# A change to a kernel

A Trainium2 kernel in raw Bass. Each change is traced through the code before it is run; then its result is given, and at the end why.

## The inputs

The reference program's inputs, by name, type and shape:

~~~text
x: float32 [32, 128, 256]
ctx_1024: float32 [32, 128, 256]
fside_BxSxS2_0: float32 [32, 128, 128]
mask_BxS2_ff1: float32 [32, 128]
L0_attn_Wq: float32 [256, 256]
L0_attn_Wk: float32 [256, 256]
L0_attn_Wv: float32 [256, 256]
L0_attn_Wo: float32 [256, 256]
L0_xattn_Wq: float32 [256, 256]
L0_xattn_bq: float32 [256]
L0_xattn_Wk: float32 [256, 256]
L0_xattn_bk: float32 [256]
L0_xattn_Wv: float32 [256, 256]
L0_xattn_bv: float32 [256]
L0_xattn_Wo: float32 [256, 256]
L0_xattn_bo: float32 [256]
L0_ffn_w_gate: float32 [1024, 256]
L0_ffn_w_up: float32 [1024, 256]
L0_ffn_w_down: float32 [256, 1024]
~~~

## The kernel

This version passes the check below. Parts that the changes do not touch are left out, as marked.

~~~python
from contextlib import ExitStack
import numpy as np
import concourse.bass as bass
from concourse import mybir
F32 = mybir.dt.float32
F32R = mybir.dt.float32r
F16 = mybir.dt.float16
BF16 = mybir.dt.bfloat16
ALU = mybir.AluOpType
ACT = mybir.ActivationFunctionType
AXX = mybir.AxisListType.X
P = 128
B, T, D = 32, 128, 256
H, DH = 16, 16
KT = D // P
INNER = 1024
IT = INNER // P
HG = 4
NG = H // HG
VW = DH + 1
SLOTS = 4
PART_OF_SLOT = {"q": (0, 0, 1, 1), "k": (0, 1, 0, 1)}
EPS = 1e-5
SCALE = DH ** -0.5
NEG = -1e30
MAGIC = 1.5 * 2.0 ** 23
QMAX = 127.0
GB = 4
NGRP = B // GB
LOOP_FIRST, LOOP_LAST = 1, B // 4 - 1
class Unit:
    def __init__(self, i, u):
        self.i, self.u = i, u
    def n(self, k=0, times=1):
        return self.i * (4 * times) + (self.u + k) * times
    def half(self, k, times):
        return self.i * (2 * times) + (self.u + k) // 2 * times
    def par(self, k=0):
        return (self.u + k) % 2
    def pair_par(self, k=0):
        return (self.u + k) // 2 % 2
    def has(self, k):
        return not isinstance(self.i, int) or 0 <= 4 * self.i + self.u + k < B
# ... lines 44 to 59 left out
def heads(ap):
    return ap.rearrange("p (h d) -> p h d", d=DH)
def over_heads(ap):
    return ap.unsqueeze(1).to_broadcast([ap.shape[0], HG, ap.shape[1]])
def setup_block(nc, m, a):
    with ExitStack() as ctx:
        def sb(name, shape, dt):
            return ctx.enter_context(nc.sbuf_tensor(name, shape, dt))
        def sem(name):
            return ctx.enter_context(nc.semaphore(name))
# ... lines 70 to 94 left out
        def _(sp):
            for n in ("gate", "up", "down"):
                sp.dma_start(raw[n][:, :].rearrange("p (k n) -> p k n", n=a[n].shape[1]),
                             a[n].rearrange("(k p) n -> p k n", p=P)).then_inc(ffn_loaded, 16)
        @block.scalar
        def _(act):
            for dst, src in loads:
                act.dma_start(dst, src).then_inc(loaded, 16)
            act.wait_ge(loaded, 16 * len(loads))
            nc.scalar.copy(m.ident[:, :], consts[:, 0:P]).then_inc(act_step, 1)
            nc.scalar.copy(m.ident_bf[:, :], consts[:, 0:P]).then_inc(act_step, 1)
            nc.scalar.copy(m.causal[:, :, :], consts[:, P:3 * P].rearrange("p (s t) -> p s t", s=2)).then_inc(act_step, 1)
            nc.scalar.copy(m.head_rows[:, :, :], sel_raw[:, :].rearrange("p (h t) -> p h t", t=P)).then_inc(act_step, 1)
            for n in ("wo1", "wo2"):
                nc.scalar.copy(m.split[n][0][:, :, :], m.wt[n][:, :, :]).then_inc(act_step, 1)
            act.wait_ge(act_step, 6)
        @block.gpsimd
        def _(pool):
            nc.gpsimd.memset(ones[:, :], 1.0).then_inc(ones_set, 1)
            nc.gpsimd.memset(m.minus_half[:, :], -0.5).then_inc(ones_set, 1)
            nc.gpsimd.memset(m.eps_col[:, :], EPS).then_inc(ones_set, 1)
            pool.wait_ge(ones_set, 3)
            for j, n in enumerate(("wo1", "wo2")):
                pool.wait_ge(act_step, 5 + j)
                nc.gpsimd.tensor_tensor(m.split[n][1][:, :, :], m.wt[n][:, :, :], m.split[n][0][:, :, :].bitcast(F32),
                                        ALU.subtract).then_inc(ones_set, 1)
            pool.wait_ge(ones_set, 5)
        @block.tensor
        def _(pe):
            pe.wait_ge(ones_set, 1)
            pe.wait_ge(sizes_done, 3)
            nc.tensor.matmul(m.bank[0][:, 0:3], ones[:, :], sizes[:, :], start=True, stop=True).then_inc(sums_done, 1)
        @block.vector
        def _(dve):
            dve.wait_ge(ffn_loaded, 48)
            for j, n in enumerate(("gate", "up", "down")):
                nc.vector.tensor_reduce(sizes[:, j:j + 1], raw[n][:, :], AXX, ALU.add,
                                        apply_absolute_value=True).then_inc(sizes_done, 1)
            dve.wait_ge(sums_done, 1)
            link(dve, nc.vector.tensor_scalar(m.mean_size[:, :], m.bank[0][:, 0:3], 1.0 / (INNER * D), 1e-5,
                                              ALU.mult, ALU.max), step, 1)
            link(dve, nc.vector.reciprocal(inv[:, :], m.mean_size[:, :]), step, 2)
            for j, n in enumerate(("gate", "up", "down")):
                r = raw[n][:, :]
                link(dve, nc.vector.tensor_scalar(r, r, inv[:, j:j + 1], MAGIC, ALU.mult, ALU.add), step, 3 + 3 * j)
                link(dve, nc.vector.tensor_scalar(r, r, MAGIC, 1.0, ALU.subtract, ALU.min), step, 4 + 3 * j)
                link(dve, nc.vector.tensor_scalar(m.ternary[n][:, :, :].rearrange("p k n -> p (k n)"), r, -1.0, None,
                                                  ALU.max), step, 5 + 3 * j)
            link(dve, nc.vector.tensor_scalar(m.gate_col[:, :], m.mean_size[:, 0:1], 0.5 / QMAX, None, ALU.mult), step, 12)
            link(dve, nc.vector.scalar_tensor_tensor(out=m.prod_col[:, :], in0=m.gate_col[:, :], scalar=1.0 / QMAX,
                                                in1=m.mean_size[:, 1:2], op0=ALU.mult, op1=ALU.mult), step, 13)
            link(dve, nc.vector.tensor_scalar(m.down_col[:, :], m.mean_size[:, 2:3], 1.0 / QMAX, None, ALU.mult), step, 14)
            dve.wait_ge(loaded, 16 * len(loads))
            link(dve, nc.vector.tensor_scalar(m.key_neg[:, :], m.key_neg[:, :], 0.0, NEG, ALU.is_equal, ALU.mult), step, 15)
            link(dve, nc.vector.tensor_scalar(m.key_col[:, :], m.key_col[:, :], 0.0, NEG, ALU.is_equal, ALU.mult), step, 16)
            link(dve, nc.vector.tensor_scalar(m.nan_col[:, :], m.nan_col[:, :], 0.0, 3e38, ALU.is_equal, ALU.mult), step, 17)
            link(dve, nc.vector.tensor_scalar(m.nan_col[:, :], m.nan_col[:, :], 3e38, 0.0, ALU.mult, ALU.mult), step, 18)
            for j in range(2):
                for v in (m.v_self, m.v_cross):
                    nc.vector.memset(v[j][:, :, :, 1, DH], 0.0)
                    nc.vector.memset(v[j][:, :, :, 0, DH], 1.0)
            nc.vector.memset(inv[:, 0:1], 0.0).then_inc(step, 1)
            dve.wait_ge(step, 19)
def projection_block(nc, m, a):
    with ExitStack() as ctx:
        def sb(name, shape, dt):
            return ctx.enter_context(nc.sbuf_tensor(name, shape, dt))
        def sem(name):
            return ctx.enter_context(nc.semaphore(name))
        TOK = GB * T
# ... lines 165 to 178 left out
        t_ps, ht_ready = sem("t_ps"), sem("ht_ready")
# ... lines 180 to 185 left out
        STORES = 8 * 16
# ... lines 187 to 195 left out
        def _(sp):
            def load(i, v):
                j = i * 2 + v
                sp.dma_start(m.x[:, bass.ts(j, GB), :], a["x"][bass.ts(j, GB)].rearrange("b t d -> t b d")).then_inc(x_in[v], 16)
                sp.dma_start(ctx_t[v][:, :, :], a["ctx_t"][:, bass.ts(j, TOK)].rearrange("(k p) t -> p k t", p=P)).then_inc(c_in[v], 16)
            def store(i, v):
                j = i * 2 + v
                sp.wait_ge(q_lo, j * 2 + 2)
                sp.wait_ge(k2_lo, j * 2 + 2)
                sp.wait_ge(k_lo, j * 2 + 2)
                for n in ("q1", "k1", "k2"):
                    for s in range(2):
                        sp.dma_start(m.scratch[n][s, :, bass.ts(j, TOK)].rearrange("(k p) t -> p k t", p=P),
                                     part[n][v][:, s, :, :]).then_inc(stored[v], 16)
                sp.wait_ge(v_lo, j * 2 + 2)
                sp.wait_ge(v2_lo, j * 2 + 2)
                for n, t in (("v1", m.v_self), ("v2", m.v_cross)):
                    sp.dma_start(m.scratch[n][bass.ts(j, GB)].rearrange("b t f -> t b f"),
                                 t[v][:, :, :, :, :].rearrange("p b h s d -> p b (h s d)")).then_inc(stored[v], 16)
            load(0, 0)
            load(0, 1)
            def unit(i, v, _):
                if not isinstance(i, int) or i < NGRP // 2 - 1:
                    sp.wait_ge(k2_ps, i * 4 + 2 * v + 2)
                    load(i + 1, v)
                store(i, v)
            over_groups(sp, unit)
            for v in range(2):
                sp.wait_ge(stored[v], STORES * NGRP // 2)
        @block.tensor
        def _(pe):
            def turn(i, v):
                j = i * 2 + v
                pe.wait_ge(h_ready, j + 1)
                wait(pe, ht_ready, j * 2)
                for k in range(KT):
                    for b in range(GB):
                        last = nc.tensor.transpose(m.bank[6 + k][:, b * T:(b + 1) * T],
                                                   h[v][:, b, k * P:(k + 1) * P], m.ident[:, :])
                    last.then_inc(t_ps, 1)
            def width_major(w, rhs, banks, done):
                for mt in range(KT):
                    for k in range(KT):
                        last = nc.tensor.matmul(m.bank[banks + mt][:, :], m.wt[w][:, k, mt * P:(mt + 1) * P],
                                                rhs[:, k, :], start=(k == 0), stop=(k == KT - 1))
                    last.then_inc(done, 1)
            def token_major(w, lhs, banks, done):
                for b in range(GB):
# ... lines 244 to 247 left out
                    if b % 2:
                        last.then_inc(done, 1)
            def unit(i, v, more):
                j = i * 2 + v
                pe.wait_ge(ht_ready, j * 2 + 2)
                wait(pe, k_lo, j * 2)
                width_major("wq1", h_t[v], 0, q_ps)
                pe.wait_ge(c_in[v], i * 16 + 16)
                wait(pe, v2_full, j * 2)
                width_major("wk2", ctx_t[v], 2, k2_ps)
                pe.wait_ge(q_lo, j * 2 + 2)
                width_major("wk1", h_t[v], 0, k_ps)
                wait(pe, v_lo, j * 2)
                token_major("wv1", h_t[v], 4, v_ps)
                if more:
                    turn(i + (v + 1) // 2, (v + 1) % 2)
                pe.wait_ge(k2_full, j * 2 + 2)
                token_major("wv2", k_full, 2, v2_ps)
# ... lines 266 to 268 left out
        def _(act):
            def turned(i, v):
                j = i * 2 + v
                for k in range(KT):
                    act.wait_ge(t_ps, j * 2 + k + 1)
                    nc.scalar.copy(h_t[v][:, k, :], m.bank[6 + k][:, :]).then_inc(ht_ready, 1)
            def unit(i, v, more):
                j = i * 2 + v
                wait(act, stored[v], i * STORES)
                for mt in range(KT):
                    act.wait_ge(q_ps, j * 2 + mt + 1)
                    nc.scalar.mul(part["q1"][v][:, 0, mt, :], m.bank[mt][:, :], SCALE).then_inc(q_hi, 1)
                wait(act, k2_lo, j * 2)
                for mt in range(KT):
                    act.wait_ge(k2_ps, j * 2 + mt + 1)
                    nc.scalar.activation(k_full[:, mt, :], m.bank[2 + mt][:, :], ACT.Identity,
                                         bias=m.bias_k[:, mt:mt + 1]).then_inc(k2_full, 1)
                for mt in range(KT):
                    act.wait_ge(k_ps, j * 2 + mt + 1)
                    nc.scalar.copy(part["k1"][v][:, 0, mt, :], m.bank[mt][:, :]).then_inc(k_hi, 1)
                for c in range(2):
                    act.wait_ge(v_ps, j * 2 + c + 1)
                    nc.scalar.copy(m.v_self[v][:, 2 * c:2 * c + 2, :, 0, 0:DH],
                                   m.bank[4 + c][:, :].rearrange("p (b h d) -> p b h d", h=H, d=DH)).then_inc(v_hi, 1)
                if more:
                    turned(i + (v + 1) // 2, (v + 1) % 2)
                for c in range(2):
                    act.wait_ge(v2_full, j * 2 + c + 1)
                    nc.scalar.copy(m.v_cross[v][:, 2 * c:2 * c + 2, :, 0, 0:DH],
                                   v_full[:, 2 * c:2 * c + 2, :].rearrange("p b (h d) -> p b h d", d=DH)).then_inc(v2_hi, 1)
            turned(0, 0)
            over_groups(act, unit)
# ... lines 301 to 357 left out
        def _(pool):
            def rsqrt(i, v):
                j = i * 2 + v
                pool.wait_ge(ve_ready, j + 1)
                nc.gpsimd.tensor_tensor(rstd[:, :], ve[:, :], m.minus_half[:, :], ALU.pow).then_inc(rs_ready, 1)
            def unit(i, v, more):
                j = i * 2 + v
                for mt in range(KT):
                    pool.wait_ge(k2_hi, j * 2 + mt + 1)
                    nc.gpsimd.tensor_tensor(part["k2"][v][:, 1, mt, :], k_full[:, mt, :], part["k2"][v][:, 0, mt, :],
                                            ALU.subtract).then_inc(k2_lo, 1)
                if more:
                    rsqrt(i + (v + 1) // 2, (v + 1) % 2)
                for c in range(2):
                    pool.wait_ge(v2_hi, j * 2 + c + 1)
                    nc.gpsimd.tensor_tensor(m.v_cross[v][:, 2 * c:2 * c + 2, :, 1, 0:DH],
                                            v_full[:, 2 * c:2 * c + 2, :].rearrange("p b (h d) -> p b h d", d=DH),
                                            m.v_cross[v][:, 2 * c:2 * c + 2, :, 0, 0:DH], ALU.subtract).then_inc(v2_lo, 1)
            rsqrt(0, 0)
            over_groups(pool, unit)
def attention_block(nc, m, a, cross):
    tag = "x" if cross else "s"
    qn, kn, vn, wo = ("q2", "k2", "v2", "wo2") if cross else ("q1", "k1", "v1", "wo1")
    DRAIN = 5 if cross else 2
    LN = 7 if cross else 2
    with ExitStack() as ctx:
        def sb(name, shape, dt):
            return ctx.enter_context(nc.sbuf_tensor(f"{tag}_{name}", shape, dt))
        def sem(name):
            return ctx.enter_context(nc.semaphore(f"{tag}_{name}"))
        s_bank, st_bank = m.bank[0:2], m.bank[2:4]
        y_bank, g_bank, u_bank, w_bank = m.bank[4:8]
        w_bf = w_bank[:, :].bitcast(BF16)
        ht_bf = u_bank[:, :].bitcast(BF16)
        mt_bf = (s_bank[0] if cross else u_bank)[:, :].bitcast(BF16)
        qs = [sb(f"q_stack{j}", [SLOTS * DH, H, 2 * T], F16) for j in range(2)]
        ks = [sb(f"k_stack{j}", [SLOTS * DH, H, 2 * T], F16) for j in range(2)]
        v = [sb(f"v{j}", [P, H, 2, VW], F16) for j in range(2)]
        neg_max = sb("neg_max", [P, H], F32)
        nm = sb("nm", [P, 2, H], BF16)
        nm_t = sb("nm_t", [2 * H, T], BF16)
        p_hi = sb("p_hi", [P, H, T], F16)
        p_lo = sb("p_lo", [P, H, T], F16)
        p_full = [sb(f"p_full{j}", [P, HG, T], F32) for j in range(2)]
        l_safe = sb("l_safe", [P, H], F32)
        l_inv = sb("l_inv", [P, H], F32)
        y = sb("y", [P, D], F32)
        yt_full = sb("yt_full", [P, KT, T], F32)
        yt_hi = sb("yt_hi", [P, KT, T], F32R)
        yt_lo = sb("yt_lo", [P, KT, T], F32R)
        stats = sb("stats", [P, 6], F32)
        mv = sb("mv", [P, 2], F32)
        ve = sb("ve", [P, 1], F32)
# ... lines 411 to 414 left out
        s_ready, max_done, nm_step, nm_ready = sem("s_ready"), sem("max_done"), sem("nm_step"), sem("nm_ready")
        mt_ps, mt_ready, st_ready, exp_done, pl_done = (
            sem("mt_ps"), sem("mt_ready"), sem("st_ready"), sem("exp_done"), sem("pl_done"))
        pv_done, y_step, y_ready, yt_ps, yt_mid, yt_ready, wo_done = (
            sem("pv_done"), sem("y_step"), sem("y_ready"), sem("yt_ps"), sem("yt_mid"), sem("yt_ready"), sem("wo_done"))
        pool_step = sem("pool_step")
        x_step, ve_ready, rs_ready, h_ready, ht_ps, ht_ready = (
            sem("x_step"), sem("ve_ready"), sem("rs_ready"), sem("h_ready"), sem("ht_ps"), sem("ht_ready"))
        if cross:
            raw_n = [sb(f"raw_n{j}", [P, T], F32) for j in range(2)]
# ... lines 425 to 461 left out
        def _(sp):
# ... lines 463 to 473 left out
            def unit(t):
                if cross and t.has(3):
                    sp.wait_ge(posn_ready, t.n(2))
                    load_raw("side", raw_n, rawn_in, t.n(3), t.par(3))
                if cross and t.has(2):
                    sp.wait_ge(post_mid, t.n(1))
                    load_raw("side_t", raw_t, rawt_in, t.n(2), t.par(2))
                if t.u % 2 and t.has(3):
                    sp.wait_ge(st_ready, t.n(1, NG))
                    load_stacks(t.half(3, 1), t.pair_par(3))
                if t.has(1) and t.has(-1):
                    sp.wait_ge(pv_done, t.n(0))
                    load_v(t.n(1), t.par(1))
                if not cross and t.u % 2 == 0 and t.has(-4):
                    sp.wait_ge(q_lo, t.half(-2, 1))
                    for s in range(2):
                        sp.dma_start(m.scratch["q2"][s, :, bass.ts(t.half(-4, 1), 2 * T)].rearrange("(k p) t -> p k t", p=P),
                                     q_part[t.pair_par(-4)][:, s, :, :]).then_inc(q_stored[t.pair_par(-4)], 16)
                if cross and t.has(-5):
                    sp.wait_ge(out_ready, t.n(-4))
                    sp.dma_start(a["out"][t.n(-5)], m.x[:, t.n(-5), :]).then_inc(out_done, 16)
# ... lines 495 to 510 left out
            else:
                for j in range(2):
                    sp.wait_ge(q_stored[j], 32 * (B // 4 + 1))
        @block.tensor
        def _(pe):
            def scores(t, k, g):
                bank, par, half = s_bank[g % 2], t.pair_par(k), t.par(k) * T
                wait(pe, max_done, t.n(k, NG) + g - (0 if cross and g == 1 else 1))
                if g == 0:
                    pe.wait_ge(stack_in[par], pair_count(t, k))
                    if cross:
                        wait(pe, mt_ready, t.n(k))
                    if cross:
                        pe.wait_ge(posn_ready, t.n(k + 1))
                if cross:
                    nc.tensor.matmul(bank[:, :], ident_r[:, :], over_heads(pos_n[t.par(k)][:, :]),
                                     start=True, stop=False, skip_group_check=True)
                else:
                    nc.tensor.matmul(bank[:, :], m.ident_bf[:, :], over_heads(m.causal[:, 0, :]),
                                     start=True, stop=False, skip_group_check=True)
                for j in range(HG):
                    hd = g * HG + j
                    last = nc.tensor.matmul(bank[:, j * T:(j + 1) * T], qs[par][:, hd, half:half + T],
                                            ks[par][:, hd, half:half + T], start=False, stop=(j == HG - 1),
                                            skip_group_check=True)
                last.then_inc(s_ready, 1)
            def pair_count(t, k):
                slots = 2 * SLOTS * 16
# ... lines 539 to 541 left out
            def turned_scores(t, g):
                bank, par, half = st_bank[g % 2], t.pair_par(), t.par() * T
                wait(pe, exp_done, t.n(0, NG) + g - 1)
                if g == 0:
                    pe.wait_ge(mt_ready, t.n(1))
                    if cross:
                        pe.wait_ge(post_ready, t.n(1))
                if cross:
                    nc.tensor.matmul(bank[:, :], ident_r[:, :], over_heads(pos_hi[t.par()][:, :]),
                                     start=True, stop=False, skip_group_check=True)
                    nc.tensor.matmul(bank[:, :], ident_r[:, :], over_heads(pos_lo[t.par()][:, :]),
                                     start=False, stop=False, skip_group_check=True)
                else:
                    nc.tensor.matmul(bank[:, :], m.ident_bf[:, :], over_heads(m.causal[:, 1, :]),
                                     start=True, stop=False, skip_group_check=True)
                for j in range(HG):
                    hd = g * HG + j
                    nc.tensor.matmul(bank[:, j * T:(j + 1) * T], m.head_rows[:, hd, :], nm_t[:, :],
                                     start=False, stop=False, skip_group_check=True)
                    last = nc.tensor.matmul(bank[:, j * T:(j + 1) * T], ks[par][:, hd, half:half + T],
                                            qs[par][:, hd, half:half + T], start=False, stop=(j == HG - 1),
                                            skip_group_check=True)
                last.then_inc(st_ready, 1)
            def turn_max(t, k):
                pe.wait_ge(nm_ready, t.n(k + 1))
                nc.tensor.transpose(mt_bf[0:2 * H, 0:T], nm[:, :, :].rearrange("p s h -> p (s h)"),
                                    m.ident_bf[:, :]).then_inc(mt_ps, 1)
            def weighted_values(t, k, g):
                pe.wait_ge(pl_done, t.n(k, NG) + g + 1)
                if g == 0:
                    pe.wait_ge(v_in[t.par(k)], t.half(k, 16) + 16)
                    wait(pe, y_ready, t.n(k))
                for j in range(HG):
                    hd = g * HG + j
                    out = y_bank[:, hd * VW:(hd + 1) * VW]
                    vh, vl = v[t.par(k)][:, hd, 0, :], v[t.par(k)][:, hd, 1, :]
                    nc.tensor.matmul(out, p_hi[:, hd, :], vh, start=True, stop=False)
                    nc.tensor.matmul(out, p_hi[:, hd, :], vl, start=False, stop=False)
                    last = nc.tensor.matmul(out, p_lo[:, hd, :], vh, start=False, stop=True)
                if g == NG - 1:
                    last.then_inc(pv_done, 1)
            def turn_y(t):
                pe.wait_ge(y_ready, t.n(0))
                if cross and t.has(-4):
                    pe.wait_ge(ct_ready, t.n(-3))
                elif not cross and t.has(-2):
                    pe.wait_ge(ht_ready, t.n(-1))
                for k in range(KT):
                    last = nc.tensor.transpose(w_bank[:, k * T:(k + 1) * T], y[:, k * P:(k + 1) * P], m.ident[:, :])
                last.then_inc(yt_ps, 1)
            def project(t):
                pe.wait_ge(yt_ready, t.n(0))
                products = [(y_part, w_part, k) for k in range(KT)
                            for y_part, w_part in ((yt_hi, 0), (yt_hi, 1), (yt_lo, 0))]
                for j, (y_part, w_part, k) in enumerate(products):
                    last = nc.tensor.matmul(w_bank[:, D:2 * D], y_part[:, k, :], m.split[wo][w_part][:, k, :],
                                            start=(j == 0), stop=(j == len(products) - 1))
                last.then_inc(wo_done, 1)
            def turn_h(t):
                pe.wait_ge(h_ready, t.n(-1))
                if cross and t.has(-3):
                    pe.wait_ge(c_done, t.n(-2, 2))
                for k in range(KT):
                    if cross:
                        last = nc.tensor.transpose(ht_bf[:, k * T:(k + 1) * T], hq[:, k * P:(k + 1) * P], m.ident_bf[:, :])
                    else:
                        last = nc.tensor.transpose(w_bank[:, k * T:(k + 1) * T], h[:, k * P:(k + 1) * P], m.ident[:, :])
                last.then_inc(ht_ps, 1)
            def cross_queries(t):
                pe.wait_ge(ht_ready, t.n(-1))
                if t.has(-5):
                    pe.wait_ge(q_full_ready, t.half(-3, 1))
                for mt in range(KT):
                    for k in range(KT):
                        last = nc.tensor.matmul(g_bank[:, mt * 2 * T:(mt + 1) * 2 * T],
                                                m.wt["wq2"][:, k, mt * P:(mt + 1) * P], h_t[t.pair_par(-3)][:, k, :],
                                                start=(k == 0), stop=(k == KT - 1))
                last.then_inc(q_ps, 1)
            def gate_up(t, j):
                if j == 0:
                    pe.wait_ge(ht_ready, t.n(-2))
                wait(pe, c_done, t.n(-3, 2) + j)
                for w, bank in (("gate", g_bank), ("up", u_bank)):
                    for k in range(KT):
                        last = nc.tensor.matmul(bank[:, :], hq_t[:, k, :], m.ternary[w][:, k, j * 512:(j + 1) * 512],
                                                start=(k == 0), stop=(k == KT - 1))
                last.then_inc(gu_ps, 1)
            def turn_c(t):
                pe.wait_ge(cq_ready, t.n(-3))
                if t.has(-2):
                    pe.wait_ge(x_step, t.n(-2, LN) + 1)
                for j in range(IT):
                    last = nc.tensor.transpose(w_bf[:, j * T:(j + 1) * T], cq[:, j * P:(j + 1) * P], m.ident_bf[:, :])
                last.then_inc(ct_ps, 1)
            def output_read(t):
                if cross and t.has(-5):
                    pe.wait_ge(out_ready, t.n(-4))
            def down(t):
                pe.wait_ge(ct_ready, t.n(-3))
                if t.has(1):
                    pe.wait_ge(max_done, t.n(2, NG))
                else:
                    wait(pe, out_ready, t.n(-4))
                for j in range(IT):
                    last = nc.tensor.matmul(s_bank[1][:, 0:D], cq_t[:, j, :], m.ternary["down"][:, j, :],
                                            start=(j == 0), stop=(j == IT - 1))
                last.then_inc(d_ps, 1)
            def self_unit(t):
                nxt, cur, prev = t.has(1), t.has(0), t.has(-1)
                if nxt:
                    scores(t, 1, 0)
                if cur:
                    turned_scores(t, 0)
                if prev:
                    weighted_values(t, -1, 2)
                if nxt:
                    scores(t, 1, 1)
                if cur:
                    turned_scores(t, 1)
                if prev:
                    weighted_values(t, -1, 3)
                if nxt:
                    scores(t, 1, 2)
                if cur:
                    turned_scores(t, 2)
                if t.has(-2):
                    turn_h(t)
                if nxt:
                    scores(t, 1, 3)
                if cur:
                    weighted_values(t, 0, 0)
                if prev:
                    turn_y(t)
                if cur:
                    turned_scores(t, 3)
                    weighted_values(t, 0, 1)
                if nxt:
                    turn_max(t, 1)
                if prev:
                    project(t)
                if t.u % 2 and t.has(-3):
                    cross_queries(t)
            def cross_unit(t):
                nxt, cur, prev = t.has(1), t.has(0), t.has(-1)
                if nxt:
                    scores(t, 1, 0)
                if cur:
                    turned_scores(t, 0)
                if prev:
                    weighted_values(t, -1, 3)
                if t.has(-3):
                    gate_up(t, 0)
                output_read(t)
                if nxt:
                    scores(t, 1, 1)
                if cur:
                    turned_scores(t, 1)
                if t.has(-4):
                    turn_c(t)
                if nxt:
                    scores(t, 1, 2)
                if cur:
                    weighted_values(t, 0, 0)
                if prev:
                    turn_y(t)
                if t.has(-3):
                    gate_up(t, 1)
                if nxt:
                    scores(t, 1, 3)
                if cur:
                    turned_scores(t, 2)
                    weighted_values(t, 0, 1)
                    turned_scores(t, 3)
                if prev:
                    project(t)
                if nxt:
                    turn_max(t, 1)
                if t.has(-2):
                    turn_h(t)
                if cur:
                    weighted_values(t, 0, 2)
                if t.has(-4):
                    down(t)
            if cross:
                pe.wait_ge(ident_ready, 1)
            first = Unit(0, -1)
            for g in range(NG):
                scores(first, 1, g)
            turn_max(first, 1)
            over_units(pe, cross_unit if cross else self_unit, DRAIN)
        @block.scalar
        def _(act):
            def maxima(t, k):
                act.wait_ge(mt_ps, t.n(k + 1))
                nc.scalar.copy(nm_t[:, :], mt_bf[0:2 * H, 0:T]).then_inc(mt_ready, 1)
            def exps(t, g):
                act.wait_ge(st_ready, t.n(0, NG) + g + 1)
                bank = st_bank[g % 2][:, :].rearrange("p (h t) -> p h t", t=T)
                nc.scalar.activation(p_hi[:, g * HG:(g + 1) * HG, :], bank, ACT.Exp)
                wait(act, pl_done, t.n(0, NG) + g - 1)
                nc.scalar.activation(p_full[g % 2][:, :, :], bank, ACT.Exp).then_inc(exp_done, 1)
            def turned_rows(t):
                act.wait_ge(ht_ps, t.n(-1))
                rows = ht_bf if cross else w_bank
                half = t.par(-2) * T
                dst = hq_t[:, :, :] if cross else h_t[t.pair_par(-2)][:, :, half:half + T]
                nc.scalar.copy(dst, rows[:, 0:D].rearrange("p (k t) -> p k t", t=T)).then_inc(ht_ready, 1)
            def turned_y(t):
                act.wait_ge(yt_ps, t.n(0))
                nc.scalar.copy(yt_full[:, :, :], w_bank[:, 0:D].rearrange("p (k t) -> p k t", t=T))
                nc.scalar.copy(yt_hi[:, :, :], w_bank[:, 0:D].rearrange("p (k t) -> p k t", t=T)).then_inc(yt_mid, 1)
            def gate_tanh(t, j):
                if j == 0:
                    act.wait_ge(gs_ready, t.n(-2))
                act.wait_ge(gu_ps, t.n(-3, 2) + j + 1)
                nc.scalar.activation(tanh[:, :], g_bank[:, :], ACT.Tanh,
                                     scale=gate_scale[t.par(-3)][:, :]).then_inc(th_done, 1)
            def scaled_rows(t):
                act.wait_ge(x_step, t.n(-1, LN))
                nc.scalar.activation(h_round[:, :], h[:, :], ACT.Copy, bias=MAGIC, scale=row_scale[:, :]).then_inc(hr_ready, 1)
            def rounded_rows(t):
                act.wait_ge(hr_ready, t.n(-1))
                nc.scalar.activation(hq[:, :], h_round[:, :], ACT.Copy, bias=-MAGIC).then_inc(h_ready, 1)
            def self_unit(t):
                nxt, cur, prev = t.has(1), t.has(0), t.has(-1)
                if cur:
                    exps(t, 0)
                    exps(t, 1)
                    exps(t, 2)
                if t.has(-2):
                    turned_rows(t)
                if prev:
                    turned_y(t)
                if cur:
                    exps(t, 3)
                if nxt:
                    maxima(t, 1)
                if t.u % 2 and t.has(-3):
                    act.wait_ge(q_full_ready, t.half(-1, 1))
                    act.wait_ge(q_stored[t.pair_par(-3)], stored_count(t))
                    nc.scalar.copy(q_part[t.pair_par(-3)][:, 0, :, :], q_full[:, :, :]).then_inc(q_hi, 1)
            def cross_unit(t):
                nxt, cur, prev = t.has(1), t.has(0), t.has(-1)
                if t.has(-4):
                    act.wait_ge(cr_ready, t.n(-3))
                    nc.scalar.activation(cq[:, :], c[:, :], ACT.Copy, bias=-MAGIC).then_inc(cq_ready, 1)
                if cur:
                    exps(t, 0)
                if t.has(-3):
                    gate_tanh(t, 0)
                if cur:
                    exps(t, 1)
                if t.has(-4):
                    act.wait_ge(ct_ps, t.n(-3))
                    nc.scalar.copy(cq_t[:, :, :], w_bf[:, :].rearrange("p (j t) -> p j t", t=T)).then_inc(ct_ready, 1)
                if prev:
                    turned_y(t)
                if t.has(-3):
                    gate_tanh(t, 1)
                if t.has(-2):
                    scaled_rows(t)
                if cur:
                    exps(t, 2)
                if t.has(-2):
                    rounded_rows(t)
                if cur:
                    exps(t, 3)
                if nxt:
                    maxima(t, 1)
                    side_lead(t, 1)
                if t.has(-2):
                    turned_rows(t)
            def side_lead(t, k):
                act.wait_ge(post_step, t.n(k + 1))
                wait(act, st_ready, t.n(k - 1, NG))
                nc.scalar.copy(pos_hi[t.par(k)][:, :], pos_full[:, :]).then_inc(post_mid, 1)
            def stored_count(t):
                return t.i * 32 + (t.u - 3) // 4 * 32 + 32
            if cross:
                side_lead(Unit(0, -1), 1)
            maxima(Unit(0, -1), 1)
            over_units(act, cross_unit if cross else self_unit, DRAIN)
        @block.vector
        def _(dve):
            def row_max(t, k, g):
                dve.wait_ge(s_ready, t.n(k, NG) + g + 1)
                if g == 0:
                    wait(dve, nm_ready, t.n(k))
                nc.vector.tensor_reduce(neg_max[:, g * HG:(g + 1) * HG],
                                        s_bank[g % 2][:, :].rearrange("p (h t) -> p h t", t=T), AXX, ALU.max,
                                        negate=True).then_inc(max_done, 1)
            def split_max(t, k):
                dve.wait_ge(max_done, t.n(k + 1, NG))
                nc.vector.tensor_copy(nm[:, 0, :], neg_max[:, :]).then_inc(nm_step, 1)
# ... lines 836 to 845 left out
            def normalise(t):
                dve.wait_ge(y_step, t.n(-1, 2) + 2)
                nc.vector.tensor_tensor(heads(y[:, :]), yv[:, :, 0:DH],
                                        l_inv[:, :].unsqueeze(2).to_broadcast([P, H, DH]), ALU.mult).then_inc(y_ready, 1)
            def residual(t):
                x = m.x[:, t.n(-1), :]
                dve.wait_ge(wo_done, t.n(0))
                if cross:
                    dve.wait_ge(bo_ready, t.n(0))
                    ins = nc.vector.scalar_tensor_tensor(out=x, in0=w_bank[:, D:2 * D], scalar=m.nan_col[:, bass.ds(t.n(-1), 1)],
                                                         in1=x, op0=ALU.add, op1=ALU.add)
                else:
                    ins = nc.vector.tensor_tensor(x, w_bank[:, D:2 * D], x, ALU.add)
                ins.then_inc(x_step, 1)
            def row_stats(t):
                nc.vector.bn_stats(stats[:, :], m.x[:, t.n(-2), :]).then_inc(x_step, 1)
            def row_moments():
                nc.vector.bn_aggr(mv[:, :], stats[:, :]).then_inc(ve_ready, 1)
            def next_rows(t):
                dve.wait_ge(rs_ready, t.n(-1))
                if cross:
                    wait(dve, h_ready, t.n(-2))
                ins = nc.vector.tensor_scalar(h[:, :], m.x[:, t.n(-2), :], mv[:, 0:1], rstd[:, :], ALU.subtract, ALU.mult)
                ins.then_inc(x_step if cross else h_ready, 1)
            def row_sizes(t):
                dve.wait_ge(x_step, t.n(-2, LN) + 3)
                nc.vector.tensor_reduce(act_scale[:, :], h[:, :], AXX, ALU.max, apply_absolute_value=True).then_inc(x_step, 1)
            def row_ranges(t):
                dve.wait_ge(x_step, t.n(-2, LN) + 4)
                nc.vector.tensor_scalar(amax[:, :], act_scale[:, :], 1e-5, None, ALU.max).then_inc(x_step, 1)
            def row_scales(t):
                dve.wait_ge(x_step, t.n(-2, LN) + 5)
                nc.vector.reciprocal(act_scale[:, :], amax[:, :]).then_inc(x_step, 1)
                nc.vector.tensor_scalar(gate_scale[t.par(-2)][:, :], amax[:, :], m.gate_col[:, :], None, ALU.mult)
                nc.vector.scalar_tensor_tensor(out=prod_scale[t.par(-2)][:, :], in0=amax[:, :], scalar=amax[:, :],
                                               in1=m.prod_col[:, :], op0=ALU.mult, op1=ALU.mult).then_inc(gs_ready, 1)
                dve.wait_ge(x_step, t.n(-2, LN) + 6)
                nc.vector.tensor_scalar(row_scale[:, :], act_scale[:, :], QMAX, None, ALU.mult).then_inc(x_step, 1)
            def gated_product(t, j):
                if j == 0:
                    wait(dve, cq_ready, t.n(-3))
                dve.wait_ge(th_done, t.n(-3, 2) + j + 1)
                link(dve, nc.vector.scalar_tensor_tensor(out=gated[:, :], in0=tanh[:, :], scalar=1.0, in1=g_bank[:, :],
                                                         op0=ALU.add, op1=ALU.mult), a_step, t.n(-3, 2) + j + 1)
                nc.vector.tensor_tensor(c[:, j * 512:(j + 1) * 512], gated[:, :], u_bank[:, :], ALU.mult).then_inc(c_done, 1)
# ... lines 891 to 916 left out
            def self_unit(t):
                nxt, prev, post = t.has(1), t.has(-1), t.has(-2)
                if post:
                    dve.wait_ge(x_step, t.n(-2, LN) + 1)
                if nxt:
                    row_max(t, 1, 0)
                if post:
                    row_stats(t)
                    dve.wait_ge(x_step, t.n(-2, LN) + 2)
                if nxt:
                    row_max(t, 1, 1)
                if post:
                    row_moments()
                if prev:
                    row_sums(t)
                    inverse_sums(t)
                    normalise(t)
                if post:
                    next_rows(t)
                if nxt:
                    row_max(t, 1, 2)
                    row_max(t, 1, 3)
                    split_max(t, 1)
                    split_rest(t, 1)
                if prev:
                    residual(t)
                if t.u % 2 and t.has(-3):
                    dve.wait_ge(q_ps, t.half(-1, 1))
                    wait(dve, q_lo, t.half(-3, 1))
                    for mt in range(KT):
                        ins = nc.vector.tensor_scalar(q_full[:, mt, :], g_bank[:, mt * 2 * T:(mt + 1) * 2 * T],
                                                      m.bias_q[:, mt:mt + 1], SCALE, ALU.add, ALU.mult)
                    ins.then_inc(q_full_ready, 1)
            def cross_unit(t):
                nxt, prev, post, ffn = t.has(1), t.has(-1), t.has(-2), t.has(-3)
                if nxt:
                    row_max(t, 1, 0)
                if post:
                    dve.wait_ge(x_step, t.n(-2, LN) + 1)
                if t.has(-5):
                    output(t)
                if post:
                    row_stats(t)
                    dve.wait_ge(x_step, t.n(-2, LN) + 2)
                if prev:
                    row_sums(t)
                if post:
                    row_moments()
                if prev:
                    inverse_sums(t)
                if nxt:
                    row_max(t, 1, 1)
                if prev:
                    normalise(t)
                if ffn:
                    gated_product(t, 0)
                if post:
                    next_rows(t)
                if nxt:
                    row_max(t, 1, 2)
                if post:
                    row_sizes(t)
                    row_ranges(t)
                    row_scales(t)
                if nxt:
                    row_max(t, 1, 3)
                    split_max(t, 1)
                if ffn:
                    gated_product(t, 1)
                if nxt:
                    split_rest(t, 1)
                if ffn:
                    product_size(t)
                    product_range(t)
                    product_inverse(t)
                    product_factors(t)
                    round_product(t)
                if prev:
                    residual(t)
            first = Unit(0, -1)
            if cross:
                nc.vector.tensor_copy(ident_r[:, :], m.ident[:, :]).then_inc(ident_ready, 1)
            for g in range(NG):
                row_max(first, 1, g)
            split_max(first, 1)
            split_rest(first, 1)
            over_units(dve, cross_unit if cross else self_unit, DRAIN)
        @block.gpsimd
        def _(pool):
            def side_rows(t, k):
                par = t.par(k)
                pool.wait_ge(rawn_in[par], t.half(k, 16) + 16)
                wait(pool, s_ready, t.n(k - 1, NG))
                nc.gpsimd.tensor_tensor(pos_n[par][:, :], raw_n[par][:, :], m.key_neg[:, bass.ts(t.n(k), T)],
                                        ALU.add).then_inc(posn_ready, 1)
            def side_turned(t, k):
                pool.wait_ge(rawt_in[t.par(k)], t.half(k, 16) + 16)
                nc.gpsimd.tensor_tensor(pos_full[:, :], raw_t[t.par(k)][:, :],
                                        m.key_col[:, bass.ds(t.n(k), 1)].to_broadcast([P, T]),
# ... lines 1016 to 1024 left out
            def add_bias(b):
                nc.gpsimd.tensor_tensor(m.x[:, b, :], m.x[:, b, :], m.bias_o[:, :], ALU.add).then_inc(bo_ready, 1)
            def rsqrt(t):
                pool.wait_ge(ve_ready, t.n(-1))
                nc.gpsimd.tensor_tensor(ve[:, :], mv[:, 1:2], m.eps_col[:, :], ALU.add).then_inc(pool_step, 1)
                pool.wait_ge(pool_step, t.n(-1))
                nc.gpsimd.tensor_tensor(rstd[:, :], ve[:, :], m.minus_half[:, 0:1], ALU.pow).then_inc(rs_ready, 1)
            def rests(t, g):
                pool.wait_ge(exp_done, t.n(0, NG) + g + 1)
                nc.gpsimd.tensor_tensor(p_lo[:, g * HG:(g + 1) * HG, :], p_full[g % 2][:, :, :],
                                        p_hi[:, g * HG:(g + 1) * HG, :], ALU.subtract).then_inc(pl_done, 1)
            def unit(t):
                cur = t.has(0)
                if t.has(-2):
                    rsqrt(t)
                if cur:
                    rests(t, 0)
                if cross and t.has(2):
                    side_rows(t, 2)
                if cur:
                    rests(t, 1)
                if t.has(-1):
                    turned_y_rest(t)
                if cross and t.has(1):
                    side_turned(t, 1)
                if cur:
                    if cross:
                        add_bias(t.n(0))
                    rests(t, 2)
                    rests(t, 3)
                if cross and t.has(1):
                    side_rest(t, 1)
                if not cross and t.u % 2 and t.has(-3):
                    pool.wait_ge(q_hi, t.half(-1, 1))
                    nc.gpsimd.tensor_tensor(q_part[t.pair_par(-3)][:, 1, :, :], q_full[:, :, :],
                                            q_part[t.pair_par(-3)][:, 0, :, :], ALU.subtract).then_inc(q_lo, 1)
# ... lines 1061 to 1067 left out
def build(nc, a):
    m = Memory()
    with ExitStack() as ctx:
        def sb(name, shape, dt):
            return ctx.enter_context(nc.sbuf_tensor(name, shape, dt))
        m.bank = [ctx.enter_context(nc.psum_tensor(f"bank{j}", [P, 512], F32)) for j in range(8)]
# ... lines 1074 to 1079 left out
        m.key_neg, m.key_col, m.nan_col = sb("key_neg", [P, B * T], F32), sb("key_col", [P, B], F32), sb("nan_col", [P, B], F32)
        m.ident, m.ident_bf = sb("ident", [P, P], F32), sb("ident_bf", [P, P], BF16)
        m.causal = sb("causal", [P, 2, T], BF16)
        m.head_rows = sb("head_rows", [2 * H, H, P], BF16)
        m.minus_half, m.eps_col = sb("minus_half", [P, GB], F32), sb("eps_col", [P, 1], F32)
        m.mean_size = sb("mean_size", [P, 3], F32)
# ... lines 1086 to 1088 left out
        m.scratch = {n: nc.dram_tensor("parts_" + n, (2, D, B * T), F16).ap() for n in ("q1", "k1", "q2", "k2")}
        m.scratch |= {n: nc.dram_tensor("parts_" + n, (B, T, H * 2 * VW), F16).ap() for n in ("v1", "v2")}
        setup_block(nc, m, a)
        projection_block(nc, m, a)
        attention_block(nc, m, a, cross=False)
        attention_block(nc, m, a, cross=True)
# ... lines 1095 to 1097 left out
    head_rows = (np.arange(2 * H)[:, None] % H == np.arange(H)[None, :]).astype(np.float32)
    return consts, np.repeat(head_rows, P, axis=1)
def kernel(x, ctx_1024, fside_BxSxS2_0, mask_BxS2_ff1, L0_attn_Wq, L0_attn_Wk, L0_attn_Wv, L0_attn_Wo,
# ... lines 1101 to 1104 left out
    consts, head_rows = constants()
# ... lines 1106 to 1120 left out
    a = {n[3:]: nc.dram_tensor(n, v.shape, mybir.dt.from_np(v.dtype), kind="ExternalInput").ap() for n, v in arrays.items()}
    a["out"] = nc.dram_tensor("out_x", (B, T, D), F32, kind="ExternalOutput").ap()
# ... lines 1123 to 1126 left out
~~~

## The check

Each version is built for the chip and then run in the instruction-level simulator with its race detector on. The run must end, and the outputs must be finite and agree with the reference within bounds. A version can fail by a data race, a semaphore race, a deadlock, NaN or inf, wrong values, a read of memory that it has not written, or a refusal by the build. The simulator fills memory that was never written with NaN and refuses most reads of bytes that still belong to an earlier tile.

## Change 1, to the kernel above

~~~diff
--- before.py
+++ after.py
@@ -395,7 +395,7 @@
         v = [sb(f"v{j}", [P, H, 2, VW], F16) for j in range(2)]
         neg_max = sb("neg_max", [P, H], F32)
         nm = sb("nm", [P, 2, H], BF16)
-        nm_t = sb("nm_t", [2 * H, T], BF16)
+        nm_t = [sb(f"nm_t{j}", [2 * H, T], BF16) for j in range(2)]
         p_hi = sb("p_hi", [P, H, T], F16)
         p_lo = sb("p_lo", [P, H, T], F16)
         p_full = [sb(f"p_full{j}", [P, HG, T], F32) for j in range(2)]
@@ -556,7 +556,7 @@
                                      start=True, stop=False, skip_group_check=True)
                 for j in range(HG):
                     hd = g * HG + j
-                    nc.tensor.matmul(bank[:, j * T:(j + 1) * T], m.head_rows[:, hd, :], nm_t[:, :],
+                    nc.tensor.matmul(bank[:, j * T:(j + 1) * T], m.head_rows[:, hd, :], nm_t[t.par()][:, :],
                                      start=False, stop=False, skip_group_check=True)
                     last = nc.tensor.matmul(bank[:, j * T:(j + 1) * T], ks[par][:, hd, half:half + T],
                                             qs[par][:, hd, half:half + T], start=False, stop=(j == HG - 1),
@@ -585,7 +585,7 @@
                 if cross and t.has(-4):
                     pe.wait_ge(ct_ready, t.n(-3))
                 elif not cross and t.has(-2):
-                    pe.wait_ge(ht_ready, t.n(-1))
+                    pe.wait_ge(x_step, t.n(-2, LN) + 1)
                 for k in range(KT):
                     last = nc.tensor.transpose(w_bank[:, k * T:(k + 1) * T], y[:, k * P:(k + 1) * P], m.ident[:, :])
                 last.then_inc(yt_ps, 1)
@@ -599,18 +599,18 @@
                 last.then_inc(wo_done, 1)
             def turn_h(t):
                 pe.wait_ge(h_ready, t.n(-1))
+                if not cross and t.u % 2 == 0 and t.has(-4):
+                    pe.wait_ge(q_full_ready, t.half(-2, 1))
                 if cross and t.has(-3):
                     pe.wait_ge(c_done, t.n(-2, 2))
                 for k in range(KT):
                     if cross:
                         last = nc.tensor.transpose(ht_bf[:, k * T:(k + 1) * T], hq[:, k * P:(k + 1) * P], m.ident_bf[:, :])
                     else:
-                        last = nc.tensor.transpose(w_bank[:, k * T:(k + 1) * T], h[:, k * P:(k + 1) * P], m.ident[:, :])
+                        last = nc.tensor.transpose(g_bank[:, k * T:(k + 1) * T], h[:, k * P:(k + 1) * P], m.ident[:, :])
                 last.then_inc(ht_ps, 1)
             def cross_queries(t):
                 pe.wait_ge(ht_ready, t.n(-1))
-                if t.has(-5):
-                    pe.wait_ge(q_full_ready, t.half(-3, 1))
                 for mt in range(KT):
                     for k in range(KT):
                         last = nc.tensor.matmul(g_bank[:, mt * 2 * T:(mt + 1) * 2 * T],
@@ -664,14 +664,13 @@
                     scores(t, 1, 2)
                 if cur:
                     turned_scores(t, 2)
+                    weighted_values(t, 0, 0)
+                if prev:
+                    turn_y(t)
+                if nxt:
+                    scores(t, 1, 3)
                 if t.has(-2):
                     turn_h(t)
-                if nxt:
-                    scores(t, 1, 3)
-                if cur:
-                    weighted_values(t, 0, 0)
-                if prev:
-                    turn_y(t)
                 if cur:
                     turned_scores(t, 3)
                     weighted_values(t, 0, 1)
@@ -689,33 +688,34 @@
                     turned_scores(t, 0)
                 if prev:
                     weighted_values(t, -1, 3)
+                output_read(t)
+                if nxt:
+                    scores(t, 1, 1)
                 if t.has(-3):
                     gate_up(t, 0)
-                output_read(t)
-                if nxt:
-                    scores(t, 1, 1)
-                if cur:
-                    turned_scores(t, 1)
                 if t.has(-4):
                     turn_c(t)
+                if cur:
+                    turned_scores(t, 1)
                 if nxt:
                     scores(t, 1, 2)
                 if cur:
                     weighted_values(t, 0, 0)
+                if nxt:
+                    scores(t, 1, 3)
                 if prev:
                     turn_y(t)
                 if t.has(-3):
                     gate_up(t, 1)
-                if nxt:
-                    scores(t, 1, 3)
                 if cur:
                     turned_scores(t, 2)
                     weighted_values(t, 0, 1)
+                if nxt:
+                    turn_max(t, 1)
+                if cur:
                     turned_scores(t, 3)
                 if prev:
                     project(t)
-                if nxt:
-                    turn_max(t, 1)
                 if t.has(-2):
                     turn_h(t)
                 if cur:
@@ -733,7 +733,7 @@
         def _(act):
             def maxima(t, k):
                 act.wait_ge(mt_ps, t.n(k + 1))
-                nc.scalar.copy(nm_t[:, :], mt_bf[0:2 * H, 0:T]).then_inc(mt_ready, 1)
+                nc.scalar.copy(nm_t[t.par(k)][:, :], mt_bf[0:2 * H, 0:T]).then_inc(mt_ready, 1)
             def exps(t, g):
                 act.wait_ge(st_ready, t.n(0, NG) + g + 1)
                 bank = st_bank[g % 2][:, :].rearrange("p (h t) -> p h t", t=T)
@@ -742,7 +742,7 @@
                 nc.scalar.activation(p_full[g % 2][:, :, :], bank, ACT.Exp).then_inc(exp_done, 1)
             def turned_rows(t):
                 act.wait_ge(ht_ps, t.n(-1))
-                rows = ht_bf if cross else w_bank
+                rows = ht_bf if cross else g_bank
                 half = t.par(-2) * T
                 dst = hq_t[:, :, :] if cross else h_t[t.pair_par(-2)][:, :, half:half + T]
                 nc.scalar.copy(dst, rows[:, 0:D].rearrange("p (k t) -> p k t", t=T)).then_inc(ht_ready, 1)
@@ -768,10 +768,10 @@
                     exps(t, 0)
                     exps(t, 1)
                     exps(t, 2)
+                if prev:
+                    turned_y(t)
                 if t.has(-2):
                     turned_rows(t)
-                if prev:
-                    turned_y(t)
                 if cur:
                     exps(t, 3)
                 if nxt:
@@ -789,11 +789,11 @@
                     exps(t, 0)
                 if t.has(-3):
                     gate_tanh(t, 0)
-                if cur:
-                    exps(t, 1)
                 if t.has(-4):
                     act.wait_ge(ct_ps, t.n(-3))
                     nc.scalar.copy(cq_t[:, :, :], w_bf[:, :].rearrange("p (j t) -> p j t", t=T)).then_inc(ct_ready, 1)
+                if cur:
+                    exps(t, 1)
                 if prev:
                     turned_y(t)
                 if t.has(-3):
@@ -804,10 +804,11 @@
                     exps(t, 2)
                 if t.has(-2):
                     rounded_rows(t)
+                if nxt:
+                    maxima(t, 1)
                 if cur:
                     exps(t, 3)
                 if nxt:
-                    maxima(t, 1)
                     side_lead(t, 1)
                 if t.has(-2):
                     turned_rows(t)
@@ -968,18 +969,21 @@
                     row_max(t, 1, 1)
                 if prev:
                     normalise(t)
+                if post:
+                    next_rows(t)
                 if ffn:
                     gated_product(t, 0)
                 if post:
-                    next_rows(t)
+                    row_sizes(t)
                 if nxt:
                     row_max(t, 1, 2)
                 if post:
-                    row_sizes(t)
                     row_ranges(t)
+                if nxt:
+                    row_max(t, 1, 3)
+                if post:
                     row_scales(t)
                 if nxt:
-                    row_max(t, 1, 3)
                     split_max(t, 1)
                 if ffn:
                     gated_product(t, 1)
@@ -1035,10 +1039,12 @@
                                         p_hi[:, g * HG:(g + 1) * HG, :], ALU.subtract).then_inc(pl_done, 1)
             def unit(t):
                 cur = t.has(0)
-                if t.has(-2):
+                if cross and t.has(-2):
                     rsqrt(t)
                 if cur:
                     rests(t, 0)
+                if not cross and t.has(-2):
+                    rsqrt(t)
                 if cross and t.has(2):
                     side_rows(t, 2)
                 if cur:
~~~

### Trace

1. Hunks in order.
- `nm_t` becomes two SBUF tiles. `turned_scores` reads `nm_t[t.par()]` and `maxima` writes `nm_t[t.par(k)]`.
- Self `turn_y`: the wait on `ht_ready` becomes a wait on `x_step`.
- Self `turn_h` writes `g_bank` instead of `w_bank`. On even units it waits on `q_full_ready`, and `cross_queries` loses that wait.
- PE self order: `weighted_values(t, 0, 0)`, `turn_y`, `scores(t, 1, 3)`, `turn_h`.
- PE cross order: `output_read`, `gate_up`, `turn_c`, `scores` 3 and `turn_max` move.
- ACT: `turned_rows` reads `g_bank`, and in self it follows `turned_y`. In cross, the `cq_t` copy precedes `exps` 1 and `maxima` precedes `exps` 3.
- DVE cross: `next_rows`, `row_sizes`, `row_ranges` and `row_scales` move.
- Pool self: `rsqrt` follows `rests(t, 0)`.

2. Can `nm_t` be read unwritten or overwritten early? Let N be the unit's index. `maxima(Unit(0, -1), 1)` writes tile 0 and makes `mt_ready` 1. Unit 0 waits for `t.n(1)` = 1 and reads tile 0. Unit 0's `maxima(t, 1)` writes tile 1. In cross this may overlap `turned_scores(t, 3)`, which reads tile 0. Tile 1's former reader, unit N-1's fourth group, was met by ACT in `exps(t-1, 3)`. Closed. The operand stays BF16 in SBUF.

3. Does cross deadlock with `turn_max` before `turned_scores(t, 3)`? `turn_max` needs `nm_ready`, hence `split_rest`, hence `gated_product(t, 1)`, hence `gate_tanh(t, 1)`. On PE, `turn_y` and `gate_up(t, 1)` come earlier. On ACT, `gate_tanh(t, 1)` needs only `exps` 0 and 1 and `turned_y` ahead of it. `exps` 2 needs `turned_scores` 2, which precedes `turn_max`. `maxima` then precedes `exps` 3, as PE now issues them. No cycle appears.

4. Cross DVE: `scaled_rows` waits for `x_step` 7(N-1), the last increment of `row_scales`. That now follows `row_max` 3, which needs `scores` 3. PE issues `scores` 3 after `weighted_values(t, 0, 0)`, which needs `exps` 0, the first group's rest and `normalise`, all of them earlier. `next_rows` waits for `rs_ready` N-1, and Pool gives it after `row_moments`. `row_sizes` keeps its +3 wait, `row_ranges` +4 and `row_scales` +5. Order and counts agree.

5. Cross banks. `turn_max` writes `s_bank[0]` only after `nm_ready`, which needs all four maxima read. The next `scores` 0 waits for `mt_ready`. `turn_c` writes `w_bank` after `x_step` 7(N-2)+1, the residual of unit N-1. `turn_y` waits for `ct_ready`. `output_read` still precedes `scores` 1 into `s_bank[1]`. `gate_up(t, 0)` waits for `c_done` 2(N-3). These close.

6. Self `turn_y` writes `w_bank`. Its wait is 2(N-2)+1. At N=2 this is 1, the residual of index 0 performed in unit 1; at N=32 it is 61, the residual of index 30 performed in unit 31. That residual followed `project`, which followed `yt_ready`. So the earlier DVE and ACT reads of `w_bank` are finished, as far as the omitted `turned_y_rest` carries `yt_mid` to `yt_ready`. Closed.

7. `g_bank` against the query product. At N=3 `cross_queries` writes it and `q_full_ready` becomes 1. At N=4 `turn_h` waits for `half(-2, 1)` = 1; at N=32 it waits for 15, the product of unit 31. At odd N, `cross_queries` waits for `ht_ready` N-1, so both units' row copies are complete. Product against transpose closes.

8. What of consecutive transposes, from even unit N-1 to odd unit N? `turn_h(N-1)` writes `g_bank[:, 0:D]`, and ACT `turned_rows(N-1)` reads those columns. `turn_h(N)` overwrites them after waiting only `h_ready` N-1; the odd unit has no `q_full_ready` wait. Formerly `turn_y` held `ht_ready`, and that wait is gone.

Middle trip, N=5: `turned_scores(t, 0)` waits for `mt_ready` 6, produced by `maxima` in unit 4. ACT runs that after `turned_rows`, and the Trainium skill's PSUM page calls the ScalarE queue strict FIFO. While `cur` holds, the copy is therefore ordered before the new transpose.

9. Last trips. Index 31 reaches `turn_h` in unit 33, since `t.has(-2)` means N-2 = 31. `over_units` is left out, but h_t for index 31 comes from no other trip. In unit 33 `nxt`, `cur` and `prev` are all false. PE's first instruction group there is `turn_h`, with the single wait `pe.wait_ge(h_ready, t.n(-1))` = 32.

Does `h_ready` 32 imply that unit 32's `turned_rows` is done? Backward: `next_rows(33)` waits for `rs_ready` 32; Pool's `rsqrt` waits for `ve_ready` 32; DVE waits for `x_step` 63, the residual of unit 32; that waits for `wo_done` 32; `project(32)` waits for `yt_ready` 32; this follows `turned_y(32)` on ACT. In the new order ACT does `turned_y(t)` first and `turned_rows(t)` second. The chain leaves ACT before the copy out of `g_bank`.

10. Could another printed edge close it? `exps` and `maxima` do not run in unit 32. `cross_queries` waits for `ht_ready` but is odd-only, and in unit 33 it comes after `turn_h`. The wait for `q_full_ready` 15 in unit 32 concerns unit 31. `ht_ps` proves only that PE wrote the rows, not that ACT read them. In the old order `turned_rows(32)` preceded `turned_y(32)`, so this same chain would have carried it. No printed wait orders `turn_h(33)` after `turned_rows(32)`.

The PSUM page says an engine pair on one bank and quadrant must be kept apart by a semaphore. Here TensorE writes the bytes and bank that ScalarE reads. The chain through Pool and DVE is long, so the values may well survive; the ordering is missing all the same.

11. Remaining places. Self Pool: `rests(t, 0)` needs `exps` 0 from `turned_scores` 0, which needs no `next_rows` of its own unit, so no cycle. Self `h`: `next_rows` of the following unit follows `project`, which PE issues after `turn_h`, so the read of `h` is finished. The `u_bank` maxima transposes stay covered by `mt_ready` before `turned_scores` 0.

12. Weighing: the cross reordering and the `nm_t` split close. The drain of the self block leaves one write-after-read on `g_bank` unordered, between units 32 and 33. The forecast is that the race detector reports a data race on that bank. The residual doubt is a hidden wait in `turned_y_rest` or `over_units`, or a detector that flags only actual overlap.

Verdict before the run: it fails with a data race (chance of passing: 24 in 100).

### Result

The version failed with a data race.

~~~text
PsumBankConflict: PSUM bank conflict (core 0): PE WRITE(bank5) and the earlier Activation READ(bank5) both use PSUM bank 5, partitions 0-31, and nothing orders them: the earlier instruction is Activation instruction #517 and engine PE is only synchronized with Activation instructions through #516.
Prior Instruction I-3602 : ACT TensorCopy wait:S[s_ht_ps]>=31 out=[dt.float32@s_h_t1_set:[[512, 128], [256, 2], [1, 128]]] in=[dt.float32@bank5_set:[[512, 128], [1, 256]]]  update:S[s_ht_ready]++1
Current Instruction I-3240 :  PE Matmult wait:S[s_h_ready]>=32 out=[dt.float32@bank5_set:[[512, 128], [1, 128]]] in=[dt.float32@ident_set:[[128, 128], [1, 128]], dt.float32@s_h_set:[[256, 128], [1, 128]]] start_tensor_calc=True stop_tensor_calc=True is_transpose=True tile_size=(128, 128) tile_position=(0, 0) 
~~~

## Trying a fix

Step 9 found this: bank5 is `g_bank`; I-3240, waiting `s_h_ready` >= 32, is `turn_h` of unit 33, and I-3602 (`s_ht_ps` >= 31) is unit 32's `turned_rows`, ACT #517. `turn_h` must wait for that copy's own increment, `ht_ready` = `t.n(-2)` = 31.

~~~diff
--- before.py
+++ after.py
@@ -600,4 +600,6 @@
             def turn_h(t):
                 pe.wait_ge(h_ready, t.n(-1))
+                if not cross and t.has(-3):
+                    pe.wait_ge(ht_ready, t.n(-2))
                 if not cross and t.u % 2 == 0 and t.has(-4):
                     pe.wait_ge(q_full_ready, t.half(-2, 1))
~~~

Unit 2 gives `ht_ready` 1, so unit N needs N-2: unit 3 waits for 1 and unit 33 for 31, exactly the previous copy. ACT reaches that copy without anything from unit N's `turn_h`, so no cycle arises. The moves of the change stay. In cross, `c_done` already implies the earlier row copy. A second fault in the reordered cross block, which runs after the self block, or in left-out lines is the remaining risk. Chance of passing: 83 in 100.

The patched version passed the check.

The run confirms that the wait cures the race and that the moves of the change can stay; the patched version was not run on a chip. It adds order only in unit 33; earlier units already had it. "`turn_h` must wait" is too strong: as step 10 notes, `turned_rows` ahead of `turned_y` would let `h_ready` carry the order, but that undoes a move.

## Why change 1 failed

The deciding rule comes from the message and the Trainium skill's PSUM page: TensorE and ScalarE accesses to one bank and quadrant must be ordered, and the chip does not arbitrate. Before the change `turn_y` of unit 32 waited for `ht_ready` 31, and `turned_rows` preceded `turned_y`. Whether the two would meet in time behind so long a chain is not run, so harm on a chip is unclear.

The trace in hindsight. Step 9 decided it, with the chain that stops at `turned_y`; step 10 rules out the other printed edges. Step 3 is false in "needs only `exps` 0 and 1 and `turned_y` ahead of it": the `cq` copy, `gate_tanh(t, 0)` and the `cq_t` copy also stand ahead on ScalarE. The result does not turn on that. The doubt in step 12 is settled: no hidden wait in `turned_y_rest` or `over_units` orders the pair. Step 6 rested partly on the left-out `turned_y_rest`. The patched version's pass supports the conclusions of steps 2 to 7 and 11 in the simulator alone.

To carry over. When a wait that covered a read of a PSUM bank is dropped, or the reader moves later on its engine, recheck in every unit that the writer's remaining waits still reach that read, the drain units included, where most work is switched off.
